# A change to a kernel

A Trainium2 kernel in raw Bass. Each change is traced through the code before it is run; then its result is given, and at the end why.

## The inputs

From the reference program:

~~~python
kernel_name = 'mk_flamingo_gated_d2_seqx_r8_6b66bd'
~~~

The reference program's inputs, by name, type and shape:

~~~text
x: float32 [8, 56, 128]
ctx_1024: float32 [8, 1500, 128]
g_xattn: float32 [2]
g_ffn: float32 [2]
L0_xattn_Wq: float32 [128, 128]
L0_xattn_bq: float32 [128]
L0_xattn_Wk: float32 [128, 128]
L0_xattn_bk: float32 [128]
L0_xattn_Wv: float32 [128, 128]
L0_xattn_bv: float32 [128]
L0_xattn_Wo: float32 [128, 128]
L0_xattn_bo: float32 [128]
L0_ffn_gate_w: float32 [128, 8]
L0_ffn_gate_b: float32 [8]
L0_ffn_w1: float32 [8, 128, 512]
L0_ffn_b1: float32 [8, 512]
L0_ffn_w2: float32 [8, 512, 128]
L0_ffn_b2: float32 [8, 128]
L1_xattn_ln_g: float32 [128]
L1_xattn_ln_b: float32 [128]
L1_xattn_cln_g: float32 [128]
L1_xattn_cln_b: float32 [128]
L1_xattn_Wq: float32 [128, 1024]
L1_xattn_Wkv: float32 [128, 128]
L1_xattn_Wo: float32 [1024, 128]
L1_xattn_Wff1: float32 [128, 1024]
L1_xattn_Wff2: float32 [512, 128]
L1_ffn_w1: float32 [512, 128]
L1_ffn_conv_w: float32 [512, 1, 3]
L1_ffn_conv_b: float32 [512]
L1_ffn_w2: float32 [128, 512]
~~~

## The kernel

This version passes the check below. Parts that the changes do not touch are left out, as marked.

~~~python
import concourse.bass as bass
from concourse import mybir
from contextlib import ExitStack
B, S, D = 8, 56, 128
NK = 1500
H = 16
KT, NT = 125, 12
HS = H * S
HALF = HS // 2
RT = 2 * S
TOK = B * S
NTT = TOK // RT
CH, NCH = 500, 3
TPC = CH // KT
NH2 = 2 * NT
DK0, DK1 = 8, 64
NE, FF = 8, 512
FC = FF // 128
EPS = 1e-5
STACKED = 3 * 16
RSTD_TILE = 7
SUMS_AT = (0, 1)
ADD_LAG = 1
NORM_AT = 18
LAG = (0, 2)
QUERIES_AT = 5
OUT_AT = (8, 10, 14)
RING_S, RING_P = 3, 6
OUT_PARTS = 2
ROUND = 12582912.0
class Layer:
    def __init__(self, n, rows, spare, group, banks, before, beside):
        self.n, self.rows, self.spare, self.group = n, rows, spare, group
        self.tiles = HS // rows
        self.nmax = self.tiles * NCH
        self.split = (self.tiles + 1) // 2 * rows
        self.before = self.scheduled(before, banks, 2)
        self.beside = [self.scheduled(beside, (7,), ahead) for ahead in range(3)]
    def scheduled(self, places, banks, most):
        schedule, held, turn = [[] for _ in range(NH2)], {}, 0
        for p, kind, c, ahead in sorted(places):
            if ahead > most:
                continue
            bank = None
            if kind in "TKV":
                bank, turn = banks[turn % len(banks)], turn + 1
            elif kind == "R":
                bank = 7
            schedule[p].append((kind, c, ahead, bank, held.get(bank)))
            if bank is not None:
                held[bank] = (kind, c, ahead)
        return schedule
    def max_banks(self, b):
        return ((0, 1, 2, 3), (0, 1, 6))[self.n] if isinstance(b, int) and b == 0 else (0, 1)
    def max_chunk(self, c, b):
        return divmod(c, NCH) if self.n == 0 or (isinstance(b, int) and b == 0) else divmod(c, self.tiles)[::-1]
    def sums(self, bank, acc_bank, par):
        n = HS * self.group // 128
        return acc_bank[par][:, n:2 * n] if self.n == 0 else bank[7][:, 0:n]
    def context(self, par):
        return par if self.n == 0 else 0
    def items(self, s):
        return self.beside[sum(exists(s, ahead) for ahead in (1, 2))]
def spread(kind, ahead, places, first=0):
    return [(p, kind, first + c, ahead) for c, p in enumerate(places)]
def evenly(lo, hi, n):
    return [lo + i * (hi - lo + 1) // n for i in range(n)]
def placed(*counts):
    return [p for p, n in enumerate(counts) for _ in range(n)]
L0 = Layer(0, 2 * S, 96, 32, (6, 7),
           spread("K", 0, (0, 0, 1)) + spread("V", 0, (1, 2, 2))
           + spread("M", 0, evenly(5, 7, 24)) + spread("K", 1, (20, 21, 22)) + [(14, "R", 0, 0)],
           spread("V", 1, (0, 1, 2)) + spread("K", 2, (11, 13, 15)) + [(21, "R", 0, 1)]
           + spread("M", 1, placed(0, 2, 2, 1, 1, 2, 1, 1, 0, 2, 1, 1, 2, 1, 1, 1, 2, 1, 2, 0, 0, 0, 0, 0)))
L1 = Layer(1, 128, 64, 64, (7, 1),
           spread("T", 0, (0, 0, 0)) + spread("K", 0, (1, 2, 2)) + spread("V", 0, (3, 3, 3)),
# ... lines 77 to 80 left out
ALU = mybir.AluOpType
ACT = mybir.ActivationFunctionType
AX = mybir.AxisListType
def need(eng, sem, value):
    if isinstance(value, int) and value <= 0:
        return
    eng.wait_ge(sem, value)
def steps(eng, step):
    for s in range(2):
        step(s, s)
    with eng.Fori(1, B // 2 - 1) as pair:
        for par in range(2):
            step(2 * pair + par, par)
    for s in range(B - 2, B):
        step(s, s % 2)
def first_queries():
    for h in range(H):
        yield "Q", h
        for rt in range(L1.tiles):
            if min((128 * (rt + 1) - 1) // S + 1, H - 1) == h:
                for c in range(NCH):
                    yield "M", rt * NCH + c
    for c in range(FC):
        yield "F", c
def exists(s, ahead):
    return not isinstance(s, int) or s + ahead < B
def released(A, item, b):
    kind, c = item[0], item[1]
    return {"T": (A["tr_evac"], NCH * b + c + 1), "K": (A["klo_ready"], NCH * b + c + 1),
            "V": (A["v_ready"], NCH * b + c + 1), "R": (A["max_in_q"], 2 * b + 1)}[kind]
def ctx_count(b, par):
    return 8 * (b - par) + 16
def build(nc, t, out):
    ctx = ExitStack()
    with ctx:
        ctx.enter_context(nc.allow_non_contiguous_dma(reason="biases, a few hundred values each"))
        def sb(name, shape, dt=fp32):
            return ctx.enter_context(nc.sbuf_tensor(name, shape, dt))
        def sem(name):
            return ctx.enter_context(nc.semaphore(name))
        bank = [ctx.enter_context(nc.psum_tensor(f"bank{i}", [128, 512], fp32)) for i in range(8)]
# ... lines 122 to 168 left out
        KS = sb("KS", [128, 2, 4, NK], bf16)
        VS = sb("VS", [KT, 2, NT, 128])
        SP = sb("SP", [KT, 2, HALF])
        powers = sb("powers", [128, 2, NT])
        QS = sb("QS", [128, B, HS], bf16)
        QB = sb("QB", [128, B, HS], bf16)
        P = sb("P", [KT, RING_P, HALF])
# ... lines 176 to 178 left out
        MB = sb("MB", [128, L0.tiles, 32], bf16)
# ... lines 180 to 189 left out
        def q0(g):
            return QB[:, 0, g % 2 * TOK:g % 2 * TOK + TOK]
        def stacked_queries(g, j):
            return QS[:].rearrange("p b (g j q) -> p b g j q", g=4, j=4)[:, :, g, j, :]
        def sT(c):
            free = KS[:, c // 2, 2:4, :].rearrange("p a n -> p (a n)").bitcast(fp32)
            return free[:, c % 2 * TOK:c % 2 * TOK + TOK]
# ... lines 197 to 203 left out
        E = {k: sem(k) for k in """
# ... lines 205 to 213 left out
        def attention_sems(n):
            names = ("stats_v", "rstd", "shift", "cn_ready", "tr_done", "tr_evac",
                     "kproj", "khi_ready", "klo_ready", "khi_copied", "vproj", "v_ready", "max_scores", "max_taken",
                     "max_final", "max_block", "max_row", "max_in_q", "scores", "exps", "pv",
                     "sum0", "sum1", "sums_mm", "sum_rec", "normed")
            return {k: sem(f"{k}_{n}") for k in names} \
                | {f"ctx_in{par}": sem(f"ctx_in{par}_{n}") for par in range(2)} \
                | ({f"stacked{g}": sem(f"stacked{g}") for g in range(4)} if n == 0 else {})
        A0, A1 = attention_sems(0), attention_sems(1)
        block = ctx.enter_context(nc.Block())
        ctx_h = t["ctx_1024"].rearrange("b (p t) d -> b p t d", t=NT)
        NCONST, NW, NMOE, NX, NBC = [0], [0], [0], [0], [0]
        counts = {"k_in": 0, "w_in": 0, "moe_in": 0, "x_in": 0}
        def add_tile(unit, eng, A, b, half, t_):
            need(eng, A["exps"], NH2 * b + 2 * t_ + half + 1)
            if t_ == 1:
                need(eng, A["sums_mm"], b)
            else:
                need(eng, A[f"sum{half}"], (NT - 1) * b + t_ - 1)
            a = P[:, (2 * t_ + half) % RING_P, :]
            other = P[:, half, :] if t_ == 1 else SP[:, half, :]
            unit.tensor_tensor(SP[:, half, :], a, other, ALU.add).then_inc(A[f"sum{half}"], 1)
        h2 = O2[0:RT, 0:5, :].rearrange("p a n -> p (a n)")[:, 0:NTT * FF].rearrange("p (i f) -> p i f", i=NTT)
        q2 = QS[0:RT, 0:3, :].rearrange("p a n -> p (a n)")[:, 0:NTT * FF].rearrange("p (i f) -> p i f", i=NTT)
        def hqT(c):
            return QB[:, 0:2, :].rearrange("p a n -> p (a n)")[:, c * TOK:c * TOK + TOK]
        def hq_bank(c):
            return bank[(0, 1, 6, 7)[c]][:].bitcast(bf16)[:, 0:TOK]
        @block.sync
        def _(sp):
            def load(dst, src, s, key):
                sp.dma_start(dst, src).then_inc(s, 16)
                counts[key] += 16
# ... lines 247 to 258 left out
            def stack(b, par):
                need(sp, A0["klo_ready"], NCH * (b + 1))
                for g in range(4):
                    rows = slice(32 * g, 32 * g + 32)
                    for r, src in enumerate((khi, khi, klo)):
                        sp.dma_start(KS[32 * r:32 * r + 32, par, g, :], src[rows, :])\
                            .then_inc(A0[f"stacked{g}"], 16)
            def fetch(b, par):
                sp.dma_start(xT[:, par], t["ctxT"][bass.ds(b, 1)].rearrange("o d n -> d (o n)")).then_inc(A0[f"ctx_in{par}"], 16)
            def refill(b, par):
                need(sp, A0["scores"], NH2 * (b - 1))
                if exists(b, 1):
                    fetch(b + 1, 1 - par)
                stack(b, par)
# ... lines 273 to 305 left out
                             (bw1, t["bw1T"]), (bw2, t["bw2T"].rearrange("(c p) d -> p c d", p=128)),
                             (convw, t["L1_ffn_conv_w"].rearrange("(c p) o k -> p c (o k)", p=128)),
                             (convb, t["L1_ffn_conv_b"].rearrange("(c p) -> p c", p=128))):
                sp.dma_start(dst[:], src).then_inc(bc_in, 16)
            for j, k in enumerate(("ln_g", "ln_b", "cln_g", "cln_b")):
                sp.dma_start(lng[:, j:j + 1], t["L1_xattn_" + k].rearrange("(p o) -> p o", o=1)).then_inc(bc_in, 16)
            def fetch1(b, par):
                need(sp, A1["cn_ready"], NT * (b - 1))
                sp.dma_start(ctxN[:, par], ctx_h[bass.ds(b, 1)].rearrange("o p t d -> p (o t) d")).then_inc(A1[f"ctx_in{par}"], 16)
            with sp.Fori(1, B // 2) as pair:
                for j in range(2):
                    fetch1(2 * pair + j, j)
            sp.wait_ge(E["final_done"], NTT)
            sp.dma_start(out.rearrange("(n b) s d -> (b s) n d", b=2), x[:]).then_inc(out_done, 16)
            sp.wait_ge(out_done, 16)
        BC_IN = 16 * (2 * 2 + 2 + 7 + 4)
        @block.gpsimd
        def _(pool):
            filled = [0]
            def put(dst, value):
                nc.gpsimd.memset(dst, value).then_inc(fill, 1)
                filled[0] += 1
                pool.wait_ge(fill, filled[0])
            put(wq0[:, :, 3, :], 0.0)
            put(bq0[96:128, :], 0.0)
            put(powers[:, 0], -0.5)
            put(powers[:, 1], 1.5)
            put(ones[:], 1.0)
            def estimate_rstd(var, r, tmp, n, width, done):
                p = slice(0, n)
                def step(ins):
                    ins.then_inc(done[0], 1)
                    done[1] += 1
                    need(pool, done[0], done[1])
                step(nc.gpsimd.tensor_tensor(r, var, powers[p, 0, 0:width], ALU.pow))
                step(nc.gpsimd.tensor_tensor(tmp, var, r, ALU.mult))
                step(nc.gpsimd.tensor_tensor(tmp, tmp, r, ALU.mult))
                step(nc.gpsimd.tensor_tensor(tmp, tmp, powers[p, 0, 0:width], ALU.mult))
                step(nc.gpsimd.tensor_tensor(tmp, tmp, powers[p, 1, 0:width], ALU.add))
                return nc.gpsimd.tensor_tensor(r, r, tmp, ALU.mult)
            token_steps = [E["rstd_step"], 0]
            def token_rstd(k):
                row = [sm1[0:RT, i, :] for i in range(5)]
                pool.wait_ge(E["var_ready"], k + 1)
                estimate_rstd(row[2], row[4], row[3], RT, NTT, token_steps).then_inc(E["rstd_ready"], 1)
                pool.wait_ge(E["rstd_ready"], k + 1)
            def context_rstd(b, par):
                r = [st1[0:KT, 6 * par + k, :] for k in range(6)]
                need(pool, A1["stats_v"], 8 * (b + 1))
                estimate_rstd(r[2], r[5], r[3], KT, NT, [A1["rstd"], 6 * b]).then_inc(A1["rstd"], 1)
                need(pool, A1["rstd"], 6 * (b + 1))
                nc.gpsimd.tensor_tensor(r[4], r[0], r[5], ALU.mult).then_inc(A1["shift"], 1)
                need(pool, A1["shift"], b + 1)
            def sum_tiles(A, s, first=1, end=NT):
                for t_ in range(first, end):
                    add_tile(nc.gpsimd, pool, A, s, 0, t_)
                need(pool, A["sum0"], (NT - 1) * s + end - 1)
            token_rstd(0)
            for par in range(2):
                put(KS[96:128, par], 0.0)
                put(KS[96:100, par], 1.0)
            sum_tiles(A0, 0)
            with pool.Fori(1, B - 1) as s:
                sum_tiles(A0, s)
            sum_tiles(A0, B - 1, 1, RSTD_TILE)
            context_rstd(0, 0)
            sum_tiles(A0, B - 1, RSTD_TILE, NT)
            context_rstd(1, 1)
            token_rstd(1)
            put(KS[64:128, :, 1, :], 0.0)
            put(KS[64:65, :, 1, :], 1.0)
            token_rstd(2)
            pool.wait_ge(E["expert_out"], NE)
            put(QB[64:128], 0.0)
            def step1(s, par):
                sum_tiles(A1, s, 1, RSTD_TILE)
                if exists(s, 2):
                    context_rstd(s + 2, par)
                sum_tiles(A1, s, RSTD_TILE, NT)
            steps(pool, step1)
            token_rstd(3)
        @block.vector
        def _(v):
            count = {}
            def signal(ins, key="vector_chain"):
                count[key] = count.get(key, 0) + 1
                ins.then_inc(E[key], 1)
            def link(ins, key="vector_chain"):
                signal(ins, key)
                v.wait_ge(E[key], count[key])
            def layernorm(src, dst, k, meanwhile=None, twice=False):
                for i in range(NTT):
                    last = nc.vector.bn_stats(st6[0:RT, i, :], src[:, i, :])
                link(last)
                for i in range(NTT):
                    last = nc.vector.bn_aggr(sm1[0:RT, 0:2, i], st6[0:RT, i, :])
                link(last)
                factor, guard = (1.0 + EPS, EPS * EPS) if twice else (1.0, EPS)
                link(nc.vector.tensor_scalar(sm1[0:RT, 2, :], sm1[0:RT, 1, :], factor, guard, ALU.mult, ALU.add), "var_ready")
                if meanwhile:
                    meanwhile()
                v.wait_ge(E["rstd_ready"], k + 1)
                for i in range(NTT):
                    last = nc.vector.tensor_scalar(dst[:, i, :], src[:, i, :], sm1[0:RT, 0, i:i + 1], sm1[0:RT, 4, i:i + 1],
                                                   ALU.subtract, ALU.mult)
                link(last, "z_ready")
            v.wait_ge(x_in, counts["x_in"])
            layernorm(x, z, 0)
            signal(nc.vector.tensor_copy(identb[:], ident[:]), "identb_ready")
            def item(A, L, mask, kind, c, bk, b, par):
                cols = slice(c * CH, c * CH + CH)
                if kind == "K":
                    need(v, A["khi_ready"], NCH * b + c + 1)
                    if L.n == 0:
                        nc.vector.scalar_tensor_tensor(klo[:, cols], bank[bk][:, 0:CH], bk0[:, 0:1], khi[:, cols],
                                                       ALU.add, ALU.subtract).then_inc(A["klo_ready"], 1)
                    else:
                        nc.vector.tensor_copy(KS[0:64, par, 1, cols], KS[0:64, par, 0, cols]).then_inc(A["khi_copied"], 1)
                        nc.vector.tensor_tensor(KS[64:128, par, 0, cols], bank[bk][64:128, 0:CH],
                                                KS[64:128, par, 0, cols], ALU.subtract).then_inc(A["klo_ready"], 1)
                elif kind == "M":
                    need(v, A["max_scores"], L.nmax * b + c + 1)
                    rt, j = L.max_chunk(c, b)
                    banks = L.max_banks(b)
                    nc.vector.tensor_reduce(mxc[0:L.rows, rt * NCH + j:rt * NCH + j + 1], bank[banks[c % len(banks)]][0:L.rows, 0:CH],
                                            AX.X, ALU.max)\
                        .then_inc(A["max_taken"], 1)
                    if c == L.nmax - 1:
                        need(v, A["max_taken"], L.nmax * (b + 1))
                        nc.vector.tensor_reduce(mx[0:L.rows, 0:L.tiles],
                                                mxc[0:L.rows, 0:L.nmax].rearrange("p (r c) -> p r c", c=NCH), AX.X, ALU.max)\
                            .then_inc(A["max_final"], 1)
                        need(v, A["max_final"], b + 1)
                        m, blk = mx[0:L.rows, 0:L.tiles], MB[0:L.rows, 0:L.tiles]
                        if L.n == 0:
                            m, blk = m.rearrange("p (a c) -> p a c", c=2), blk.rearrange("p (a c) n -> p a c n", c=2)
                        nc.vector.tensor_tensor(blk, m[..., None].broadcast_to(list(m.shape) + [32]), mask, ALU.mult)\
                            .then_inc(A["max_block"], 1)
                elif kind == "R":
                    dst = QS if L.n == 0 else QB
                    for half, (lo, hi) in enumerate(((0, L.split), (L.split, HS))):
                        need(v, A["max_row"], 2 * b + half + 1)
                        nc.vector.tensor_copy(dst[L.spare:L.spare + 32, bass.ds(b, 1), lo:hi].rearrange("p o n -> p (o n)"),
                                              (bank[7], bank[0])[half][L.spare:L.spare + 32, 0:hi - lo])\
                            .then_inc(A["max_in_q"], 1)
            def normalise(A, L, b, par, parts=1):
                n_ = HS * L.group // 128 // parts
                need(v, A["sums_mm"], b + 1)
                for part in range(parts):
                    cols = slice(part * n_, part * n_ + n_)
                    nc.vector.reciprocal(rsum[:, cols], L.sums(bank, acc_bank, par)[:, cols]).then_inc(A["sum_rec"], 1)
                    need(v, A["sum_rec"], b + 1 + part)
                    if part == 0:
                        need(v, A["pv"], NT * (b + 1))
                    nc.vector.tensor_tensor(O2[:, part * n_ // S:(part + 1) * n_ // S, bass.ds(b * S, S)],
                                            acc_bank[par][:, cols].rearrange("p (a q) -> p a q", q=S),
                                            rsum[:, cols].rearrange("p (a q) -> p a q", q=S), ALU.mult)\
                        .then_inc(A["normed"], 1)
            def stats1(b, par, k):
                A = A1
                if k < NT:
                    if k == 0:
                        need(v, A[f"ctx_in{par}"], ctx_count(b, par))
                        need(v, A["cn_ready"], NT * (b - 1))
                    ins = nc.vector.bn_stats(st6[0:KT, k, :], ctxN[:, par, k, :])
                    if k == NT - 1:
                        ins.then_inc(A["stats_v"], 1)
                    return
                need(v, A["stats_v"], 8 * b + 1)
                f = [st6[0:KT, :, k] for k in range(6)]
                r = [st1[0:KT, 6 * par + k, :] for k in range(6)]
                steps = [0]
                def step(ins):
                    steps[0] += 1
                    ins.then_inc(A["stats_v"], 1)
                    need(v, A["stats_v"], 8 * b + 1 + steps[0])
                step(nc.vector.tensor_tensor(r[1], f[1], f[4], ALU.subtract))
                step(nc.vector.tensor_tensor(r[0], f[1], f[4], ALU.add))
                step(nc.vector.tensor_scalar(r[0], r[0], -0.5, None, ALU.mult))
                step(nc.vector.tensor_tensor(r[1], r[1], r[1], ALU.mult))
                step(nc.vector.tensor_tensor(r[2], f[2], f[5], ALU.add))
                step(nc.vector.tensor_scalar(r[2], r[2], 1.0 / D, EPS, ALU.mult, ALU.add))
                step(nc.vector.scalar_tensor_tensor(r[2], r[1], 0.25, r[2], ALU.mult, ALU.add))
                assert steps[0] == 7
            def add_bv(first, end):
                signal(nc.vector.tensor_scalar(O2[:, 0:4, first:end], O2[:, 0:4, first:end], bv0[:, 0:1], None, ALU.add),
                       "acc_divided")
            def output_weights():
                v.wait_ge(moe_in, counts["moe_in"])
                for j in range(4):
                    last = nc.vector.tensor_scalar(wo0[:, j, :], woT[:], qmask[:, j:j + 1], None, ALU.mult)
                signal(last, "wo0_ready")
                v.wait_ge(A0["normed"], B - 1)
                add_bv(0, (B - 2) * S)
            def step(A, L, mask, s, par):
                for p in range(NH2):
                    if p == SUMS_AT[L.n] and not (isinstance(s, int) and s == 0):
                        normalise(A, L, s - 1, 1 - par)
                        if L.n == 0 and isinstance(s, int) and s == B - 1:
                            output_weights()
                    for kind, c, ahead, bk, _ in L.items(s)[p]:
                        item(A, L, mask, kind, c, bk, s + ahead, (par + ahead) % 2)
                    if L.n == 1 and exists(s, 2) and p <= NT:
                        stats1(s + 2, par, p)
                    if L.n == 0 and isinstance(s, int) and s == B - 1:
                        parts = [(b, k) for b in range(2) for k in range(NT + 1)]
                        for b, k in parts[p * len(parts) // NH2:(p + 1) * len(parts) // NH2]:
                            stats1(b, b, k)
                    t_, odd = divmod(p - ADD_LAG, 2)
                    if L.n == 1 and odd == 0 and t_ >= 1:
                        add_tile(nc.vector, v, A, s, 1, t_)
                for t_ in range((NH2 - 1 - ADD_LAG) // 2 + 1, NT if L.n == 1 else 0):
                    add_tile(nc.vector, v, A, s, 1, t_)
            mask0 = mmask0[:][:, None, :, :].broadcast_to([L0.rows, L0.tiles // 2, 2, 32])
            mask1 = mmask1[:][:, None, :].broadcast_to([L1.rows, L1.tiles, 32])
            def prepare(A, L, mask, places):
                for items in places:
                    for kind, c, b, bk, _ in items:
                        item(A, L, mask, kind, c, bk, b, b)
            prepare(A0, L0, mask0, L0.before[:QUERIES_AT])
            v.wait_ge(w_in, counts["w_in"])
            for g in range(4):
                v.wait_ge(E["q0_hi"], g + 1)
                link(nc.vector.scalar_tensor_tensor(q0(g)[32:64, :], q0_bank[g][32:64, 0:TOK], bq0[32:64, g:g + 1],
                                                    q0(g)[32:64, :], ALU.add, ALU.subtract), "q0_lo")
                for j in (2, 3):
                    last = nc.vector.tensor_scalar(stacked_queries(g, j), q0(g).rearrange("p (b q) -> p b q", b=B),
                                                   qmask[:, j:j + 1], None, ALU.mult)
                signal(last, "q0_stacked")
            prepare(A0, L0, mask0, L0.before[QUERIES_AT:])
            steps(v, lambda s, par: step(A0, L0, mask0, s, par))
            normalise(A0, L0, B - 1, 1)
            v.wait_ge(A0["normed"], B)
            add_bv((B - 2) * S, B * S)
            v.wait_ge(E["tanh_ready"], 1)
            v.wait_ge(E["wo0_done"], 1)
            ob = moe[:]
            link(nc.vector.tensor_tensor(ob, bank[0][0:RT, :].rearrange("p (i d) -> p i d", i=NTT),
                                         bo_bc[0:RT, None, :].broadcast_to([RT, NTT, 128]), ALU.add))
            link(nc.vector.scalar_tensor_tensor(x[:], ob, tgates[0:RT, 0:1], x[:], ALU.mult, ALU.add))
            layernorm(x, z, 1, lambda: prepare(A1, L1, mask1, L1.before[0:2]))
            prepare(A1, L1, mask1, L1.before[2:QUERIES_AT])
            v.wait_ge(E["logits_done"], 1)
            L, E_, s1, s2, o1, o2, w_, m_, t_ = (sm[:, k] for k in range(9))
            def col(k):
                return sm1[0:RT, 8 + k, :]
            def bc(a):
                return a[:, :, None].broadcast_to([RT, NTT, NE])
            link(nc.vector.tensor_tensor(L, bank[3][0:RT, 0:NTT * NE].rearrange("p (i e) -> p i e", e=NE),
                                         gb_bc[0:RT, None, :].broadcast_to([RT, NTT, NE]), ALU.add))
            link(nc.vector.tensor_reduce(col(0), L, AX.X, ALU.max))
            link(nc.vector.tensor_tensor(L, L, bc(col(0)), ALU.subtract), "logit_ready")
            v.wait_ge(E["gate_exp"], 1)
            link(nc.vector.tensor_reduce(col(1), E_, AX.X, ALU.add))
            link(nc.vector.reciprocal(col(2), col(1)))
            link(nc.vector.tensor_tensor(s1, E_, bc(col(2)), ALU.mult))
            def first_best(s, o):
                link(nc.vector.tensor_reduce(col(3), s, AX.X, ALU.max))
                link(nc.vector.tensor_tensor(t_, s, bc(col(3)), ALU.is_equal))
                link(nc.vector.tensor_tensor(t_, t_, iota8[:], ALU.mult))
                link(nc.vector.tensor_reduce(col(4), t_, AX.X, ALU.max))
                link(nc.vector.tensor_tensor(o, iota8[:], bc(col(4)), ALU.is_equal))
            first_best(s1, o1)
            link(nc.vector.scalar_tensor_tensor(s2, o1, -2.0, s1, ALU.mult, ALU.add))
            first_best(s2, o2)
            link(nc.vector.tensor_tensor(m_, o1, o2, ALU.add))
# ... lines 572 to 575 left out
            def add_expert(e):
                v.wait_ge(E["expert_out"], e + 1)
                for i in range(NTT):
                    y = bank[6][0:RT, i * 128:i * 128 + 128]
                    if e == 0:
                        last = nc.vector.tensor_scalar(moe[:, i, :], y, m_[:, i, e:e + 1], None, ALU.mult)
                    else:
                        last = nc.vector.scalar_tensor_tensor(moe[:, i, :], y, m_[:, i, e:e + 1], moe[:, i, :],
                                                              ALU.mult, ALU.add)
                link(last, "expert_added")
            def weigh(e):
                if e >= 2:
                    v.wait_ge(E["xw_tr"], e - 1)
                signal(nc.vector.tensor_tensor(xw[:, e % 2], z[:], w_[:, :, e:e + 1].broadcast_to([RT, NTT, 128]), ALU.mult),
                       "xw_ready")
            def weight_means():
                v.wait_ge(bc_in, BC_IN)
                for k, w in enumerate((bw1[:], bw2[:].rearrange("p c d -> p (c d)"))):
                    signal(nc.vector.tensor_reduce(wqs[:, k:k + 1], w, AX.X, ALU.add, apply_absolute_value=True), "wabs_ready")
            def ternary():
                v.wait_ge(E["wmean_done"], 1)
                link(nc.vector.tensor_scalar(wqs[:, 2:4], bank[7][:, 0:2], 1.0 / (D * FF), EPS, ALU.mult, ALU.max), "wmean_read")
                link(nc.vector.reciprocal(wqs[:, 4:6], wqs[:, 2:4]))
                for k, w in enumerate((bw1[:], bw2[:].rearrange("p c d -> p (c d)"))):
                    link(nc.vector.tensor_scalar(w, w, wqs[:, 4 + k:5 + k], ROUND, ALU.mult, ALU.add))
                    link(nc.vector.tensor_scalar(w, w, ROUND, 1.0, ALU.subtract, ALU.min))
                    if k == 0:
                        link(nc.vector.tensor_scalar(w, w, -1.0, wqs[:, 2:3], ALU.max, ALU.mult))
                    else:
                        link(nc.vector.tensor_scalar(bw2t[:].rearrange("p c d -> p (c d)"), w, -1.0, None, ALU.max))
            weigh(0)
# ... lines 607 to 627 left out
            def query(h):
                v.wait_ge(E["q1_hi"], h + 1)
                q = slice(h * S, h * S + S)
                signal(nc.vector.tensor_tensor(QB[0:64, :, q], q1_bank[h % 3][0:64, 0:TOK].rearrange("p (b q) -> p b q", b=B),
                                               QS[0:64, :, q], ALU.subtract), "q1_lo")
            def gate(c):
                v.wait_ge(E["ff_tanh"], c + 1)
                e1, hb, gb = O2[:, c, :], bank[2 + 2 * (c % 2)][:, 0:TOK], bank[3 + 2 * (c % 2)][:, 0:TOK]
                link(nc.vector.scalar_tensor_tensor(e1, e1, 1.0, gb, ALU.add, ALU.mult))
                link(nc.vector.scalar_tensor_tensor(sT(c), e1, 0.5, hb, ALU.mult, ALU.mult), "ff_silu")
            for kind, c in first_queries():
                if kind == "Q":
                    query(c)
                elif kind == "M":
                    item(A1, L1, mask1, "M", c, None, 0, 0)
                else:
                    gate(c)
            v.wait_ge(fill, 12)
# ... lines 646 to 652 left out
            def row_scale(inv):
                link(nc.vector.tensor_scalar(inv, inv, EPS, 1.0 / 127.0, ALU.max, ALU.mult))
                link(nc.vector.reciprocal(sm1[0:RT, 20, :], inv))
                return sm1[0:RT, 20, :]
# ... lines 657 to 708 left out
        def _(a):
            def done(ins, key):
                ins.then_inc(E[key], 1)
            def item(A, L, kind, c, bk, b, par):
# ... lines 713 to 717 left out
                elif kind == "K":
                    need(a, A["kproj"], NCH * b + c + 1)
                    if L.n == 0:
# ... lines 721 to 723 left out
                        ins = nc.scalar.activation(khi[:, cols], bank[bk][:, 0:CH], ACT.Identity, bias=bk0[:, 0:1])
                    else:
                        ins = nc.scalar.copy(KS[:, par, 0, cols], bank[bk][:, 0:CH])
                    ins.then_inc(A["khi_ready"], 1)
                elif kind == "V":
                    need(a, A["vproj"], NCH * b + c + 1)
                    first = 0 if L.n == 0 else DK1
                    nc.scalar.copy(VS[:, par, c * TPC:c * TPC + TPC, 0:128 - first],
                                   bank[bk][0:KT, :].rearrange("p (t n) -> p t n", t=TPC)[:, :, first:128])\
                        .then_inc(A["v_ready"], 1)
            def normalise(b, par, first, end):
                if first == 0:
                    need(a, A1["shift"], b + 1)
                    need(a, A1["tr_done"], NCH * (b - 1))
                for t_ in range(first, end):
                    nc.scalar.activation(cn[par][:, t_, :], ctxN[:, par, t_, :], ACT.Identity,
                                         bias=st1[0:KT, 6 * par + 4, t_:t_ + 1], scale=st1[0:KT, 6 * par + 5, t_:t_ + 1])\
                        .then_inc(A1["cn_ready"], 1)
            def step(A, L, scale, s, par):
                for k in range(NH2):
                    need(a, A["scores"], NH2 * s + k + 1)
                    old = k // 2 - RING_P // 2
                    need(a, A["pv"], NT * s + old + 1)
                    if L.n == 1 or k % 2 == 0:
                        need(a, A[f"sum{k % 2}"], (NT - 1) * s + (max(old, 1) if old >= 0 else old + 1))
                    nc.scalar.activation(P[:, k % RING_P, :], score_bank[k % RING_S][0:KT, 0:HALF], ACT.Exp, scale=scale)\
                        .then_inc(A["exps"], 1)
                    if k >= 1:
                        for kind, c, ahead, bk, _ in L.items(s)[k - 1]:
                            item(A, L, kind, c, bk, s + ahead, (par + ahead) % 2)
                    if L.n == 0 and isinstance(s, int) and s == B - 1 and k >= NH2 - NT // 2:
                        first = 2 * (k - NH2 + NT // 2)
                        normalise(0, 0, first, first + 2)
                    if L.n == 1 and exists(s, 2) and NORM_AT <= k < NORM_AT + NT // 2:
                        first = 2 * (k - NORM_AT)
                        normalise(s + 2, par, first, first + 2)
            def prepare(A, L, places):
                for items in places:
                    for kind, c, b, bk, _ in items:
                        item(A, L, kind, c, bk, b, b)
# ... lines 764 to 769 left out
            def mask(g):
                a.wait_ge(E["q0_lo"], g + 1)
                for j in range(2):
                    last = nc.scalar.activation(stacked_queries(g, j), q0(g).rearrange("p (b q) -> p b q", b=B), ACT.Identity,
                                                scale=qmask[:, j:j + 1])
                done(last, "q0_masked")
# ... lines 776 to 795 left out
            def weighed(e):
                a.wait_ge(E["xw_tr"], e + 1)
                if e >= 2:
                    a.wait_ge(E["up_done"], FC * (e - 2) + FC)
                done(nc.scalar.copy(xwT[:, e % 2, :], bank[e % 2][:, 0:TOK]), "xwT_ready")
            weighed(0)
            for e in range(NE):
                for c in range(FC):
                    if c == 0 and e >= 2:
                        a.wait_ge(E["expert_out"], e - 1)
                    a.wait_ge(E["up_done"], FC * e + c + 1)
# ... lines 807 to 816 left out
            def query(h):
                a.wait_ge(E["q1_proj"], h + 1)
                done(nc.scalar.copy(QS[:, :, h * S:h * S + S], q1_bank[h % 3][:, 0:TOK].rearrange("p (b q) -> p b q", b=B)),
                     "q1_hi")
            def gate(c):
                a.wait_ge(E["ff_proj"], c + 1)
                done(nc.scalar.activation(O2[:, c, :], bank[3 + 2 * (c % 2)][:, 0:TOK], ACT.Tanh, scale=0.5), "ff_tanh")
# ... lines 824 to 845 left out
        def _(pe):
            def done(ins, key):
                ins.then_inc(E[key], 1)
            def tokens_transposed(src, dst):
                for i in range(NTT):
                    last = nc.tensor.transpose(dst[:, i * RT:i * RT + RT], src[:, i, :], ident[0:RT, 0:RT])
                return last
            def item(A, L, kind, c, bk, after, b, par):
                if after is not None:
                    need(pe, *released(A, after, after[2]))
                elif kind != "M" and L.n == 1:
                    need(pe, A["sum_rec"], b - 1)
                elif kind == "V":
                    need(pe, A["klo_ready"], NCH * (b + 1))
# ... lines 860 to 866 left out
                elif kind == "K":
                    if L.n == 1:
                        need(pe, A["tr_evac"], NCH * b + c + 1)
                    elif c == 0:
                        need(pe, A[f"ctx_in{par}"], ctx_count(b, par))
                    nc.tensor.matmul(bank[bk][:, 0:CH], wkT[:] if L.n == 0 else wk1[:].rearrange("p a n -> p (a n)"),
                                     xT[:, L.context(par), c * CH:c * CH + CH], start=True, stop=True).then_inc(A["kproj"], 1)
                elif kind == "V":
                    need(pe, A["klo_ready"], NCH * b + c + 1)
                    for k in range(TPC):
                        kk = (c * TPC + k) * KT
                        last = nc.tensor.matmul(bank[bk][0:KT, k * 128:k * 128 + 128], xT[:, L.context(par), kk:kk + KT],
                                                wvT[:] if L.n == 0 else wv1[:], start=True, stop=True)
                    last.then_inc(A["vproj"], 1)
                elif kind == "M":
# ... lines 882 to 885 left out
                    need(pe, A["max_taken"], L.nmax * b + c + 1 - len(banks))
                    if L.n == 1 and rt == 0:
                        need(pe, A["klo_ready"], NCH * b + j + 1)
                    if L.n == 0 and j == 0 and rt % 2 == 0:
                        need(pe, A[f"stacked{rt // 2}"], STACKED * (b + 1))
                    nc.tensor.matmul(bank[banks[c % len(banks)]][0:L.rows, 0:CH],
                                     QS[:, bass.ds(b, 1), rt * L.rows:rt * L.rows + L.rows].rearrange("p o n -> p (o n)"),
                                     KS[:, par, rt // 2 if L.n == 0 else 0, j * CH:j * CH + CH],
                                     start=True, stop=True).then_inc(A["max_scores"], 1)
                elif kind == "R":
                    need(pe, A["max_block"], b + 1)
                    for rt in range(L.tiles):
                        half, col = divmod(rt * L.rows, L.split)
                        last = nc.tensor.matmul((bank[7], bank[0])[half][L.spare:L.spare + 32, col:col + L.rows],
                                                MB[0:L.rows, rt, :], identb[0:L.rows, 0:L.rows], start=True, stop=True,
                                                tile_position=(0, L.spare))
                        if col + L.rows == L.split or rt == L.tiles - 1:
                            last.then_inc(A["max_row"], 1)
            def scores(A, L, b, par, k):
                t_, half = divmod(k, 2)
                need(pe, A["exps"], NH2 * b + k + 1 - RING_S)
                if k == 0:
                    need(pe, A["max_in_q"], 2 * (b + 1))
                keys = slice(t_ * KT, t_ * KT + KT)
                dst = score_bank[k % RING_S]
                if L.n == 0:
                    for j in range(2):
                        g = 2 * half + j
                        last = nc.tensor.matmul(dst[0:KT, j * 224:j * 224 + 224], KS[:, par, g, keys],
                                                QS[:, bass.ds(b, 1), g * 224:g * 224 + 224].rearrange("p o n -> p (o n)"),
                                                start=True, stop=True)
                else:
                    cols = slice(half * HALF, half * HALF + HALF)
                    nc.tensor.matmul(dst[0:KT, 0:HALF], KS[:, par, 0, keys],
                                     QS[:, bass.ds(b, 1), cols].rearrange("p o n -> p (o n)"), start=True, stop=False)
                    last = nc.tensor.matmul(dst[0:KT, 0:HALF], KS[:, par, 1, keys],
                                            QB[:, bass.ds(b, 1), cols].rearrange("p o n -> p (o n)"), start=False, stop=True)
                last.then_inc(A["scores"], 1)
            def values(A, L, b, par, t_):
                need(pe, A["exps"], NH2 * b + 2 * t_ + 2)
                if t_ == 0:
                    need(pe, A["v_ready"], NCH * (b + 1))
                    need(pe, A["normed"], b - 1)
                n_ = HS * L.group // 128
                for g in range(128 // L.group):
                    half, col = divmod(g * n_, HALF)
                    rows = slice(L.group * g, L.group * g + L.group)
                    first = g * 32 if L.n == 0 else 0
                    p = P[:, (2 * t_ + half) % RING_P, col:col + n_]
                    last = nc.tensor.matmul(acc_bank[par][rows, 0:n_], VS[:, par, t_, first:first + L.group], p,
                                            start=(t_ == 0), stop=(t_ == NT - 1), tile_position=(0, L.group * g),
                                            skip_group_check=True)
                    if L.n == 0 and half == 1:
                        last = nc.tensor.matmul(acc_bank[par][rows, n_:2 * n_], ones[0:KT, 0:L.group], p, start=False,
                                                stop=(t_ == NT - 1), tile_position=(0, L.group * g), skip_group_check=True)
                last.then_inc(A["pv"], 1)
            def sums(A, L, b, par):
                for half in range(2 if L.n == 1 else 1):
                    need(pe, A[f"sum{half}"], (NT - 1) * (b + 1))
                n_ = HS * L.group // 128
                for g in range(128 // L.group if L.n == 1 else 2):
                    half, col = divmod(g * n_, HALF)
                    last = nc.tensor.matmul(L.sums(bank, acc_bank, par)[L.group * g:L.group * g + L.group], ones[0:KT, 0:L.group],
                                            SP[:, half, col:col + n_], start=(L.n == 1), stop=True,
                                            tile_position=(0, L.group * g), skip_group_check=True)
                last.then_inc(A["sums_mm"], 1)
            def attend(A, L, s, par, output):
                scores(A, L, s, par, 0)
                scores(A, L, s, par, 1)
                for p in range(NH2):
                    if p == SUMS_AT[L.n] and not (isinstance(s, int) and s == 0):
                        sums(A, L, s - 1, 1 - par)
                    if p + 2 < NH2:
                        scores(A, L, s, par, p + 2)
                    for kind, c, ahead, bk, after in L.items(s)[p]:
                        if after is not None:
                            after = (*after[0:2], s + after[2])
                        item(A, L, kind, c, bk, after, s + ahead, (par + ahead) % 2)
                    t_, odd = divmod(p - 1 - LAG[L.n], 2)
                    if odd == 0 and t_ >= 0:
                        values(A, L, s, par, t_)
                    elif odd == 0 and not (isinstance(s, int) and s == 0):
                        values(A, L, s - 1, 1 - par, NT + t_)
                    if isinstance(s, int) and s == B - 1 and p in OUT_AT:
                        output(OUT_AT.index(p))
                if not exists(s, 1):
                    for t_ in range((NH2 - 2 - LAG[L.n]) // 2 + 1, NT):
                        values(A, L, s, par, t_)
            def prepare(A, L, places):
                for items in places:
                    for kind, c, b, bk, after in items:
                        item(A, L, kind, c, bk, after, b, b)
            pe.wait_ge(x_in, counts["x_in"])
            pe.wait_ge(k_in, counts["k_in"])
            prepare(A0, L0, L0.before[:QUERIES_AT])
            pe.wait_ge(E["z_ready"], 1)
            done(tokens_transposed(z, bank[2]), "tok_tr")
            pe.wait_ge(w_in, counts["w_in"])
            pe.wait_ge(fill, 2)
            pe.wait_ge(E["zT_ready"], 1)
            for g in range(4):
                done(nc.tensor.matmul(q0_bank[g][:, 0:TOK], wq0[:, g].rearrange("p r n -> p (r n)"), zT[:],
                                      start=True, stop=True), "q0_proj")
            pe.wait_ge(E["q0_stacked"], 4)
            pe.wait_ge(E["q0_masked"], 4)
            pe.wait_ge(fill, 7)
            pe.wait_ge(E["identb_ready"], 1)
            prepare(A0, L0, L0.before[QUERIES_AT:])
            pe.wait_ge(fill, 9)
            def output0(i):
                pe.wait_ge(E["wo0_ready"], 1)
                pe.wait_ge(E["acc_divided"], 1 + i // (NTT - 1))
                for j in range(4):
                    last = nc.tensor.matmul(bank[0][0:RT, i * 128:i * 128 + 128], O2[:, j, i * RT:i * RT + RT], wo0[:, j, :],
                                            start=(i == 0 and j == 0), stop=(j == 3), skip_group_check=True)
                if i == NTT - 1:
                    done(last, "wo0_done")
# ... lines 1003 to 1015 left out
            def down(e):
                if e >= 1:
                    pe.wait_ge(E["expert_added"], e)
                pe.wait_ge(E["hidden_ready"], FC * e + FC)
                for i in range(NTT):
                    for c in range(FC):
                        last = nc.tensor.matmul(bank[6][0:RT, i * 128:i * 128 + 128], hT[:, e % 2, c, i * RT:i * RT + RT],
                                                w2[:, e, c, :], start=(i == 0 and c == 0), stop=(c == FC - 1),
                                                skip_group_check=True)
                done(last, "expert_out")
            prepare(A1, L1, L1.before[3:QUERIES_AT])
            need(pe, A1["v_ready"], NCH)
            def weighed(e):
                pe.wait_ge(E["xw_ready"], e + 1)
                if e >= 2:
                    pe.wait_ge(E["xwT_ready"], e - 1)
                done(tokens_transposed(xw[:, e % 2], bank[e % 2]), "xw_tr")
# ... lines 1033 to 1062 left out
            def query(h):
                if h >= 3:
                    pe.wait_ge(E["q1_lo"], h - 2)
                done(nc.tensor.matmul(q1_bank[h % 3][:, 0:TOK], wq1[:, h].rearrange("p a n -> p (a n)"), zT[:],
                                      start=True, stop=True), "q1_proj")
            def gate(c):
                pe.wait_ge(E["q1_lo"], H)
                if c >= 2:
                    pe.wait_ge(E["ff_silu"], c - 1)
                nc.tensor.matmul(bank[2 + 2 * (c % 2)][:, 0:TOK], wff1[:, c, :], zT[:], start=True, stop=True)
                done(nc.tensor.matmul(bank[3 + 2 * (c % 2)][:, 0:TOK], wff1[:, FC + c, :], zT[:], start=True, stop=True), "ff_proj")
            for kind, c in first_queries():
                if kind == "Q":
                    query(c)
                elif kind == "M":
# ... lines 1078 to 1080 left out
                    item(A1, L1, "M", c, None, None, 0, 0)
                else:
                    gate(c)
            pe.wait_ge(fill, 12)
            item(A1, L1, "R", 0, 7, ("V", 2, 0), 0, 0)
            pe.wait_ge(E["ff_silu"], FC)
            def output1(i):
                for k in (*range(H // 2, H // 2 + FC), *range(H // 2)):
                    if k == 0:
                        pe.wait_ge(A1["normed"], 2 * i + 2)
                    elif i == NTT - 1 and k < H // 2 and k % (H // 2 // OUT_PARTS) == 0:
                        pe.wait_ge(A1["normed"], 2 * i + 2 + k // (H // 2 // OUT_PARTS))
                    lhsT = O2[:, k, i * RT:i * RT + RT] if k < H // 2 else sT(k - H // 2)[:, i * RT:i * RT + RT]
                    rhs = wo1[:, k, :] if k < H // 2 else wff2[:, k - H // 2, :]
                    last = nc.tensor.matmul(bank[0][0:RT, i * 128:i * 128 + 128], lhsT, rhs, start=(i == 0 and k == H // 2),
                                            stop=(k == H // 2 - 1), skip_group_check=True)
                if i == NTT - 1:
                    done(last, "out1_done")
# ... lines 1099 to 1120 left out
            for c in range(FC):
                pe.wait_ge(E[("hqT_even", "hqT_odd")[c % 2]], c // 2 + 1)
                for i in range(NTT):
                    last = nc.tensor.matmul(bank[2][0:RT, i * 128:i * 128 + 128], hqT(c)[:, i * RT:i * RT + RT],
                                            bw2t[:, c, :], start=(i == 0 and c == 0), stop=(c == FC - 1), skip_group_check=True)
            done(last, "lin2_done")
def kernel(**inputs):
# ... lines 1128 to 1140 left out
    arrays["c_mmask1"] = -np.tile(np.arange(32) == 0, (128, 1)).astype(np.float32)
    arrays["c_iota8"] = np.tile(np.arange(NE, 0, -1, dtype=np.float32), (RT, NTT, 1))
    arrays["c_iota1"] = np.tile(np.arange(1, NE + 1, dtype=np.float32), (RT, NTT, 1))
    nc = bacc.Bacc("TRN2", target_bir_lowering=False, num_devices=1)
    t = {k: nc.dram_tensor(f"in_{k}", a.shape, mybir.dt.from_np(a.dtype), kind="ExternalInput").ap()
         for k, a in arrays.items()}
    out = nc.dram_tensor("out", (B, S, D), fp32, kind="ExternalOutput").ap()
# ... lines 1148 to 1151 left out
~~~

## The check

Each version is built for the chip and then run in the instruction-level simulator with its race detector on. The run must end, and the outputs must be finite and agree with the reference within bounds. A version can fail by a data race, a semaphore race, a deadlock, NaN or inf, wrong values, a read of memory that it has not written, or a refusal by the build. The simulator fills memory that was never written with NaN and refuses most reads of bytes that still belong to an earlier tile.

## Change 1, to the kernel above

~~~diff
--- before.py
+++ after.py
@@ -20,7 +20,6 @@
 STACKED = 3 * 16
 RSTD_TILE = 7
 SUMS_AT = (0, 1)
-ADD_LAG = 1
 NORM_AT = 18
 LAG = (0, 2)
 QUERIES_AT = 5
@@ -356,10 +355,12 @@
                 need(pool, A1["rstd"], 6 * (b + 1))
                 nc.gpsimd.tensor_tensor(r[4], r[0], r[5], ALU.mult).then_inc(A1["shift"], 1)
                 need(pool, A1["shift"], b + 1)
-            def sum_tiles(A, s, first=1, end=NT):
+            def sum_tiles(A, s, first=1, end=NT, halves=1):
                 for t_ in range(first, end):
-                    add_tile(nc.gpsimd, pool, A, s, 0, t_)
-                need(pool, A["sum0"], (NT - 1) * s + end - 1)
+                    for half in range(halves):
+                        add_tile(nc.gpsimd, pool, A, s, half, t_)
+                for half in range(halves):
+                    need(pool, A[f"sum{half}"], (NT - 1) * s + end - 1)
             token_rstd(0)
             for par in range(2):
                 put(KS[96:128, par], 0.0)
@@ -378,10 +379,10 @@
             pool.wait_ge(E["expert_out"], NE)
             put(QB[64:128], 0.0)
             def step1(s, par):
-                sum_tiles(A1, s, 1, RSTD_TILE)
+                sum_tiles(A1, s, 1, RSTD_TILE, 2)
                 if exists(s, 2):
                     context_rstd(s + 2, par)
-                sum_tiles(A1, s, RSTD_TILE, NT)
+                sum_tiles(A1, s, RSTD_TILE, NT, 2)
             steps(pool, step1)
             token_rstd(3)
         @block.vector
@@ -511,11 +512,6 @@
                         parts = [(b, k) for b in range(2) for k in range(NT + 1)]
                         for b, k in parts[p * len(parts) // NH2:(p + 1) * len(parts) // NH2]:
                             stats1(b, b, k)
-                    t_, odd = divmod(p - ADD_LAG, 2)
-                    if L.n == 1 and odd == 0 and t_ >= 1:
-                        add_tile(nc.vector, v, A, s, 1, t_)
-                for t_ in range((NH2 - 1 - ADD_LAG) // 2 + 1, NT if L.n == 1 else 0):
-                    add_tile(nc.vector, v, A, s, 1, t_)
             mask0 = mmask0[:][:, None, :, :].broadcast_to([L0.rows, L0.tiles // 2, 2, 32])
             mask1 = mmask1[:][:, None, :].broadcast_to([L1.rows, L1.tiles, 32])
             def prepare(A, L, mask, places):
~~~

### Trace

1. The diff, in order.
   - `ADD_LAG` goes; its printed uses are in the vector `step`, all removed below.
   - `sum_tiles` gains `halves=1`. It loops over halves and waits on `sum0` and, with two halves, `sum1`. It touches SP[:, half], P and A["exps"], A["sums_mm"], A["sum0"], A["sum1"].
   - `step1` (layer 1, Pool) passes `halves=2` to both calls.
   - The vector `step` loses its layer 1 half-1 `add_tile` calls and the tail loop.

2. Who increments `sum1`, and how often? Layer 0 calls keep `halves=1`, so A0["sum1"] stays at 0. The scalar engine reads it only under `if L.n == 1 or k % 2 == 0`, and `sums` on PE loops `range(2 if L.n == 1 else 1)`, so layer 0 never waits for it. In layer 1 only Pool increments it. With RSTD_TILE 7 and NT 12, step s does t_=1..6 and then 7..11, which is 11 per half. At s=0, `sum1` reaches 6 and then 11. At s=3 it runs from 33 to 39 to 44. At s=7 it ends at 88, and PE wants `(NT - 1) * (b + 1)` = 88. The counts agree, and there is one incrementer.

3. Are the new Pool operands legal and ordered? `tensor_tensor(SP, a, other, ALU.add)` is the fp32 SBUF call that Pool already makes for half 0. No PSUM operand is involved. For half 1:
   - At t_=1, `a` is P slot 3 and `other` is P slot 1. The `exps` wait is 24b+4, which covers k=1 and k=3.
   - At t_=2, the slot is 5 and the waits are `exps` 24b+6 and `sum1` 11b+1.
   - At t_=11, the slot is 23%6=5 and the waits are `exps` 24b+24 and `sum1` 11b+10.
   
   The read of SP[:, 1] is always behind the completion of its previous writer. The Trainium skill warns that consecutive Pool instructions are no barrier between cores. Here partitions 0 to 124 are the same in both, and the semaphore wait exists as well. SP half 1 is first written at t_=1 from P, before any read of it. Its rewrite at b+1 waits `sums_mm` >= b+1, after PE has read it.

4. Can the scalar engine overwrite a P slot that Pool has not read? At odd k with old >= 0 it waits `sum1` >= 11s + max(old, 1). At k=7, old=0, so it needs t_=1 done, which read slots 1 and 3. At k=11, old=2 and slot 5 needs t_=2. At k=1 of step s, old=-3 gives 11s-2, which is t_=9 of the previous step, the last user of slot 1 (k=19). Each matches. These waits name a count and not an engine, so the move keeps them.

5. Does one Pool stream for both halves deadlock? After t_=6 Pool enters `context_rstd(s + 2)`, waiting `stats_v` >= 8(s+3). Until then `sum0` and `sum1` stop at t_=6, so scalar may pass k with old <= 6, that is k <= 19. Half 0 already had this limit at k=20. The vector engine issues the statistics at p=0..12. Items at p=12 need scalar only up to k=13, whose old=3 is already served. The `cn_ready` wait, 12(s+1), is met by `normalise(s)` from two steps earlier, or from layer 0's end for s=0 and 1. Scalar's own `shift` wait comes at k=18, when `exps` has reached 24s+18, above the 24s+14 that t_=6 needs. Vector at p=1 waits on sums of s-1, finished by Pool before it enters step s. No cycle appears. At s=6 and 7 `exists(s, 2)` is false and Pool runs straight through, then `token_rstd(3)`.

6. What went with the removed vector block? The vector loses waits on `exps`, `sums_mm` and `sum1`, and PE and scalar lose the implied news that vector has reached a given p.
   - Bank 7: `sums(s-1)` writes it at p=1 of step s, waiting only on Pool's counts. Could vector still be reading it in item R for batch s? `scores(..., 0)` of step s precedes it on PE and waits `max_in_q` >= 2(s+1). K reads by vector are behind `klo_ready`, which M waits for before R can follow. Scalar reads stay tied through `exps`. The exact layer 1 places are left out.
   - Banks 0 and 1: M waits `max_taken`, R waits `max_block`, and the R read is closed by `max_in_q` as above.
   - Accumulator banks: `values` at t_=0 waits `normed` >= b-1.
   
   None of these needed the vector additions.

7. Does st1 lose an order between vector and Pool? Vector writes rows 0..2 for context s+2 over those of context s. At k=0 it waits `cn_ready` >= NT*(s+1). Those scalar normalisations waited `shift` >= s+1, which Pool raises after its last read of rows 0 and 5 of context s. Pool's write of rows 4 and 5 follows `stats_v`, which follows the same wait, so scalar has read the old ones. ctxN: `fetch1` waits `cn_ready`, which follows `shift` and so `stats_v`.

8. Does a vector buffer lose separation from itself? `rsum` is written by reciprocal and read by the following multiply. The read of the new value waits `sum_rec`. Between steps, the next reciprocal overwrites what the previous multiply read. In steps 0 to 6 the M and R waits lie between. In step 7 nothing remains: no ahead items, no statistics, no additions. So `normalise` of batch 6 is followed by that of batch 7, whose call is left out. PE's `normed` waits before `sums(7)`: 6 in `values`, and 2, 4 and 6 in `output1` for i=0..2. None names batch 6's multiply (7). Is the overwrite unsafe? It is a write after a read on one queue. The Trainium skill states that VectorE is strict FIFO and that its measured stale cases are reads after writes. The earlier multiply takes its input ahead of a later instruction, which must itself wait for `sums_mm` >= 8, many matmuls and exps later. The two reciprocals are ordered by the `sum_rec` wait. This closes on the machine; it is the thinnest margin under a strict detector.

9. Can vector's faster progress hurt O2? `normalise` writes columns b*S onward per batch, and PE's `output1` reads pairs of batches behind `normed`. Only the writer's start depends on `sums_mm`, `sum_rec` and `pv`, all retained.

10. Weighing: counts, slot reuse, SP reuse and progress all hold. The riskiest new access is Pool's half-1 addition, closed by the `exps` and `sum1` waits in `add_tile`, with bank 7 closed by `max_in_q`. The remaining doubt is the same-engine `rsum` overwrite at step 7 and the unprinted schedule lines. The forecast is that the version passes.

Verdict before the run: it passes the check (chance of passing: 80 in 100).

### Result

The version failed with a data race.

~~~text
PsumBankConflict: PSUM bank conflict (core 0): PE WRITE(bank7) and the earlier DVE READ(bank7) both use PSUM bank 7, partitions 0-31, and nothing orders them: the earlier instruction is DVE instruction #836 and engine PE is only synchronized with DVE instructions through #835.
Prior Instruction I-2822 : DVE Reciprocal wait:S[sums_mm_1]>=7 out=[dt.float32@rsum_set:[[448, 128], [1, 448]]] in=[dt.float32@bank7_set:[[512, 128], [1, 448]]]  update:S[sum_rec_1]++1
Current Instruction I-8815 :  PE Matmult wait:S[sum1_1]>=88 out=[dt.float32@bank7_set:[[512, 64], [1, 448]]] in=[dt.float32@SP_set:[[896, 125], [1, 448]], dt.float32@ones_set:[[128, 125], [1, 64]]] start_tensor_calc=True stop_tensor_calc=True tile_size=(128, 64) tile_position=(0, 0) 
~~~

## Trying a fix

The message names a DVE reciprocal reading bank 7 after `sums_mm_1` >= 7, so `normalise` of batch 6, and a PE matmul writing bank 7 after `sum1_1` >= 88, so `sums` of batch 7. PE knows DVE only through #835; the reciprocal is #836. Before the change DVE itself made the half-1 additions of step 7 after that reciprocal, so 88 implied its end. Removing `add_tile(nc.vector, v, A, s, 1, t_)` gave that count to Pool. Step 6 checked item R's reads, whereas `max_in_q` for batch 7 precedes #836. `sums` must wait for the previous reader. `sum_rec` >= b would cover the bank; `normed` >= b also covers the multiply, hence step 8's `rsum` overwrite behind `sums_mm`. Layer 0 sums use accumulator banks, already guarded in `values`.

~~~diff
--- before.py
+++ after.py
@@ -937,4 +937,6 @@
                 last.then_inc(A["pv"], 1)
             def sums(A, L, b, par):
+                if L.n == 1:
+                    need(pe, A["normed"], b)
                 for half in range(2 if L.n == 1 else 1):
                     need(pe, A[f"sum{half}"], (NT - 1) * (b + 1))
~~~

At b=7 the wait is `normed` >= 7: batch 6's multiply, which itself waited for its reciprocal. No cycle appears: batch b-1's multiply needs `pv` >= 12b, whose last matmuls PE issues at p=1 of step b, while `sums(b)` comes at p=1 of step b+1 or after the last step. `values` already makes the same wait at p=3. The count holds because only the last batch can be split. The left-out final call and its schedule remain the doubt. Chance of passing: 87 in 100.

The patched version passed the check.

The run confirms that `normed` >= b before `sums` closes the reported pair and that no deadlock follows; the patched version was not run on a chip. The patch cures the fault, with more order than bank 7 needs: PE also waits for the multiply. Whether `rsum` needed that was not tested alone. "`values` already makes the same wait at p=3" holds for b up to 6; batch 7 has no step 8.

## Why change 1 failed

The rule is in the message: PE may rewrite a bank, on the quadrants that DVE reads, only when a wait, or a chain of waits through other engines, orders it after the DVE read. The Trainium skill's PSUM page agrees: a TensorE write and a VectorE read on one bank and quadrant at once raise `PSUM_COLLISION` and spoil data. Whether the two would meet on a chip was not tested.

The trace in hindsight. Step 6 went wrong. It closed bank 7 with "`scores(..., 0)` of step s precedes it on PE and waits `max_in_q` >= 2(s+1)" and ended "None of these needed the vector additions." That argument covers `sums(s-1)` inside a step s, so it ends with `sums(6)` in step 7. Batch 7's sums have no step 8 and no further `max_in_q` wait. Step 6 also asked about the vector reads of items R and K and left out the reciprocal. Step 10 repeated the error with "bank 7 closed by `max_in_q`".

Step 8 held the needed facts. It observed that in step 7 "nothing remains" between the two normalisations, and that no `normed` wait names "batch 6's multiply (7)". It applied them to `rsum` alone and not to the other operand of `nc.vector.reciprocal(rsum[:, cols], L.sums(bank, acc_bank, par)[:, cols])`. For layer 1, `L.sums` returns `bank[7][:, 0:n]`, which PE rewrites. Asking which waits PE makes on vector before `sums(7)` would have shown it. The counts of `sum1` in step 2 are right.

To carry over. When the increments of a semaphore move to another engine, list what the old engine did earlier on its queue that the waiters relied on. Run that list for every batch, the last one included, and for the calls after the loop, where waits tied to a next step no longer exist.
